# A change to a kernel

A Trainium2 kernel in raw Bass for eight cores. Each change is traced through the code before it is run; then its result is given, and at the end why.

## The inputs

From the reference program:

~~~python
kernel_name = 'mk_prb_d1_jaxref_1024_a22f3e'
def setup_inputs(seed: int = 0):
    np.random.seed(seed)
    _w = jnp.asarray
    def _L0_attn_setup():
        import jax, jax.numpy as jnp
        import numpy as np
        B, N, H = (4, 4096, 1024)
        NUM_HEADS = 16
        HEAD_DIM = H // NUM_HEADS
        EPS = 1e-05
        def _layernorm(x, g, b):
            mu = jnp.mean(x, axis=-1, keepdims=True)
            var = jnp.mean(jnp.square(x - mu), axis=-1, keepdims=True)
            return (x - mu) * jax.lax.rsqrt(var + EPS) * g + b
        key = jax.random.key(seed)
        ks = jax.random.split(key, 12)
        s = 0.02
        return {'x': jax.random.normal(ks[0], (B, N, H), dtype=jnp.float32), 'w_qkv': jax.random.normal(ks[1], (3 * H, H), dtype=jnp.float32) * s, 'b_qkv': jax.random.normal(ks[2], (3 * H,), dtype=jnp.float32) * s, 'w_g1': jax.random.normal(ks[3], (HEAD_DIM, H), dtype=jnp.float32) * s, 'b_g1': jax.random.normal(ks[4], (HEAD_DIM,), dtype=jnp.float32) * s, 'w_g2': jax.random.normal(ks[5], (H, HEAD_DIM), dtype=jnp.float32) * s, 'b_g2': jax.random.normal(ks[6], (H,), dtype=jnp.float32) * s, 'w_out': jax.random.normal(ks[7], (H, H), dtype=jnp.float32) * s, 'b_out': jax.random.normal(ks[8], (H,), dtype=jnp.float32) * s, 'ln_g': jnp.ones((H,), dtype=jnp.float32), 'ln_b': jnp.zeros((H,), dtype=jnp.float32)}
    _L0_attn_in = _L0_attn_setup()
    def _L0_ffn_setup():
        import jax, jax.numpy as jnp
        import numpy as np
        B, T, D, E, TOP_K = (4, 4096, 1024, 8, 2)
        CAPACITY_FACTOR = 1.5
        key = jax.random.key(seed)
        k1, k2, k3 = jax.random.split(key, 3)
        x = jax.random.normal(k1, (B, T, D), dtype=jnp.float32)
        Wr = jax.random.normal(k2, (E, D), dtype=jnp.float32) * 0.02
        We = jax.random.normal(k3, (E, D, D), dtype=jnp.float32) * 0.02
        return {'x': x, 'Wr': Wr, 'We': We}
    _L0_ffn_in = _L0_ffn_setup()
    _d = {
        "L0_attn_x": _L0_attn_in["x"],
        "L0_attn_w_qkv": _L0_attn_in["w_qkv"],
        "L0_attn_b_qkv": _L0_attn_in["b_qkv"],
        "L0_attn_w_g1": _L0_attn_in["w_g1"],
        "L0_attn_b_g1": _L0_attn_in["b_g1"],
        "L0_attn_w_g2": _L0_attn_in["w_g2"],
        "L0_attn_b_g2": _L0_attn_in["b_g2"],
        "L0_attn_w_out": _L0_attn_in["w_out"],
        "L0_attn_b_out": _L0_attn_in["b_out"],
        "L0_attn_ln_g": _L0_attn_in["ln_g"],
        "L0_attn_ln_b": _L0_attn_in["ln_b"],
        "L0_ffn_Wr": _L0_ffn_in["Wr"],
        "L0_ffn_We": _L0_ffn_in["We"],
    }
    _x0 = _d["L0_attn_x"]
    _d["L0_attn_x"] = jax.random.normal(jax.random.fold_in(jax.random.key(seed), 1), (8, 2048, 1024), dtype=_x0.dtype)
    del _x0
    return _d
~~~

## The kernel

This version passes the check below.

~~~python
import contextlib
import numpy as np
import concourse.bass as bass
import concourse.mybir as mybir
from concourse.bass_utils import run_bass_kernel_spmd
F32 = mybir.dt.float32
BF16 = mybir.dt.bfloat16
U32 = mybir.dt.uint32
I32 = mybir.dt.int32
AF = mybir.ActivationFunctionType
ALU = mybir.AluOpType
AX = mybir.AxisListType
T = 2048
D = 1024
HC = 8
NT = 16
NB = 4
E = 8
CAP = 769
ET = 7
SE = ET * 128
NSLOT = E * SE
NJE = E * ET
EPS = 1e-5
class Count:
    def __init__(self, sem):
        self.sem = sem
        self.n = 0
    def up(self, k):
        self.n += k
        return (self, self.n)
class Lane:
    def __init__(self, sem):
        self.count = Count(sem)
        self.steps = []
        self.passed = {}
    def after(self, *toks):
        for tok in toks:
            if tok is None:
                continue
            c, v = tok
            if self.passed.get(c, 0) < v:
                self.passed[c] = v
                self.steps.append((None, c, v))
    def run(self, make, *toks, sig=True):
        self.after(*toks)
        if not sig:
            self.steps.append((make, None, 0))
            return None
        self.steps.append((make, self.count, 1))
        return self.count.up(1)
    def move(self, slot, out, in_, *toks):
        self.after(*toks)
        self.steps.append((lambda eng: eng.dma_start(out=out, in_=in_), slot, 16))
        return slot.up(16)
    def play(self, eng):
        for make, c, v in self.steps:
            if make is None:
                eng.wait_ge(c.sem, v)
            elif c is None:
                make(eng)
            else:
                make(eng).then_inc(c.sem, v)
def build_nc():
    nc = bass.Bass("TRN2", target_bir_lowering=False)
    def din(n, s):
        return nc.dram_tensor(n, s, F32, kind="ExternalInput").ap()
    x_tm = din("x_tm", [T, D])
    wq_t = din("wq_t", [D, D])
    wk_t = din("wk_t", [D, D])
    wv_t = din("wv_t", [D, D])
    wo_t = din("wo_t", [D, D])
    wg1_t = din("wg1_t", [D, 64])
    wg2_t = din("wg2_t", [64, D])
    wr_t = din("wr_t", [D, E])
    we = din("we", [E, D, D])
    bq_d = din("bq_d", [128, HC])
    bk_d = din("bk_d", [128, HC])
    bg1_d = din("bg1_d", [64, 1])
    bg2_d = din("bg2_d", [128, HC])
    bv_d = din("bv_d", [128, D])
    bo_d = din("bo_d", [128, D])
    gam_d = din("gam", [128, HC])
    bet_d = din("bet", [128, HC])
    ltri_d = din("ltri", [128, 128])
    ident_d = din("ident", [128, 128])
    y = nc.dram_tensor("y", [T, D], F32, kind="ExternalOutput").ap()
    xn_d = nc.dram_tensor("xn_d", [T, D], BF16, kind="Internal").ap()
    tab_d = nc.dram_tensor("tab_d", [NSLOT + 128, 1], U32, kind="Internal").ap()
    eo_d = nc.dram_tensor("eo_d", [NSLOT + 128, D], BF16, kind="Internal").ap()
    with contextlib.ExitStack() as ctx:
        def sb(n, s, d):
            return ctx.enter_context(nc.sbuf_tensor(n, s, d))
        def counter(n):
            return Count(ctx.enter_context(nc.semaphore(n)))
        xnt = sb("xnt", [128, NT * D], BF16)
        vq = sb("vq", [128, NT * D], BF16)
        stage = sb("stage", [128, NT * D], BF16)
        wring = [sb(f"wr{i}", [128, HC * D], BF16) for i in range(3)]
        wlate = sb("wlate", [128, 2 * HC * D], BF16)
        wsl = [w[:] for w in wring] + [wlate[:, 0:HC * D], wlate[:, HC * D:2 * HC * D]]
        wv3 = [w.rearrange("p (c o) -> p c o", c=HC) for w in wsl]
        xnT = xnt[:].rearrange("p (c t) -> p c t", c=HC)
        zT = xnT
        v_sb = vq[:].rearrange("p (n d) -> p n d", n=NT)
        qT = vq[:].rearrange("p (c t) -> p c t", c=HC)
        def cut(region, at, n, d=BF16):
            k = 2 if d == F32 else 1
            a = region[:, at // 2: at // 2 + n * k]
            return a.bitcast(d) if d != BF16 else a
        KB = 1024
        xf = [cut(wlate, (16 + i * 4) * KB, D, F32) for i in range(4)]
        xhi = [cut(stage, i * 2 * KB, D) for i in range(4)]
        lo = [cut(stage, (8 + i * 2) * KB, D) for i in range(2)]
        xloT = [cut(stage, (12 + i * 2) * KB, D).rearrange("p (c k) -> p c k", c=HC)
                for i in range(2)]
        xnf = [cut(stage, (16 + i * 4) * KB, D, F32) for i in range(2)]
        xg = [cut(stage, i * 2 * KB, D) for i in range(4)]
        xgT = [cut(stage, (8 + i * 2) * KB, D).rearrange("p (c k) -> p c k", c=HC)
               for i in range(3)]
        eo = [cut(stage, (14 + i * 2) * KB, D) for i in range(3)]
        n_sb = [cut(stage, (20 + i * 2) * KB, D) for i in range(4)]
        gate = [cut(stage, (28 + i) * KB, 512) for i in range(2)]
        t1 = [cut(stage, (30 + i) * KB, 512) for i in range(2)]
        xb = [cut(vq, i * 4 * KB, D, F32) for i in range(5)]
        g0 = [cut(vq, (20 + i * 2) * KB, D) for i in range(2)]
        g1 = [cut(vq, (24 + i * 2) * KB, D) for i in range(2)]
        bo_sb = cut(vq, 28 * KB, D, F32)
        bv_sb = sb("bv_sb", [128, D], F32)
        gh = sb("gh", [64, T], BF16)
        wg1_sb = sb("wg1_sb", [128, HC, 64], BF16)
        wg2_sb = sb("wg2_sb", [64, D], BF16)
        wr_f = sb("wr_f", [128, HC, E], F32)
        wr_hl = sb("wr_hl", [128, HC, 2 * E], BF16)
        ident = sb("ident_sb", [128, 128], BF16)
        ltri = sb("ltri_sb", [128, 128], BF16)
        ones = sb("ones", [128, 128], BF16)
        bq_sb = sb("bq_sb", [128, HC], F32)
        bk_sb = sb("bk_sb", [128, HC], F32)
        bg1_sb = sb("bg1_sb", [64, 1], F32)
        bg2_sb = sb("bg2_sb", [128, HC], F32)
        gam_sb = sb("gam_sb", [128, HC], F32)
        bet_sb = sb("bet_sb", [128, HC], F32)
        eps_sb = sb("eps_sb", [128, 1], F32)
        half_sb = sb("half_sb", [128, 1], F32)
        bst = sb("bst", [128, 2, 2, 6], F32)
        mv = sb("mv", [128, 2, 2], F32)
        sd = sb("sd", [128, 2], F32)
        rs = sb("rs", [128, 2], F32)
        nmr = sb("nmr", [128, 2], F32)
        eT = [sb(f"eT{i}", [128, 512], BF16) for i in range(3)]
        e_sb = [sb(f"e_sb{i}", [128, 512], BF16) for i in range(2)]
        kv_sb = sb("kv_sb", [128, HC, 128], BF16)
        kacc = sb("kacc", [128, 128], F32)
        nm = sb("nm", [128, 32], F32)
        nb = sb("nb", [128, 32], F32)
        zs = sb("zs", [128, 32], F32)
        mn = sb("mn", [128, HC], F32)
        sbs = sb("sbs", [128, 32], F32)
        zw = sb("zw", [128, 4], F32)
        zt = sb("zt", [128, 1], F32)
        rz = sb("rz", [128, 1], F32)
        sr = sb("sr", [128, 4], F32)
        lr2 = sb("lr2", [128, NT, 2 * E], F32)
        lg = sb("lg", [128, NT, E], F32)
        mx = sb("mx", [128, NT, 8], F32)
        mi = sb("mi", [128, NT, 8], U32)
        ef = sb("ef", [128, 2, NT], F32)
        io_i = sb("io_i", [128, E], I32)
        io_f = sb("io_f", [128, E], F32)
        oh = sb("oh", [128, 2, NT * E], F32)
        hb = sb("hb", [128, NT * E], BF16)
        dd = sb("dd", [128, NT], F32)
        ex = sb("ex", [128, NT], F32)
        wt = sb("wt", [128, 2, NT], F32)
        ctmp = sb("ctmp", [128, 2, NT * E], F32)
        cpos = sb("cpos", [128, NT * E], F32)
        pos = sb("pos", [128, 2, NT], F32)
        over = sb("over", [128, 2, NT], F32)
        slot_f = sb("slot_f", [128, 2, NT], F32)
        away = sb("away", [128, 2, NT], F32)
        slot = sb("slot", [128, 2 * NT], U32)
        pz_i = sb("pz_i", [128, 2], I32)
        pz_f = sb("pz_f", [128, 2], F32)
        tid = sb("tid", [128, NT], I32)
        pos_i = sb("pos_i", [128, 2 * NT], I32)
        prow = sb("prow", [128, 2 * NT], I32)
        pcol = sb("pcol", [128, 2 * NT], I32)
        trow_f = sb("trow_f", [128, 2, NT], F32)
        tcol_f = sb("tcol_f", [128, 2, NT], F32)
        trow = sb("trow", [128, 2 * NT], U32)
        tabs = sb("tabs", [128, NJE], U32)
        tz = sb("tz", [128, NJE + 1], U32)
        with nc.psum_tensor("PS", [128, 4096], F32) as PS:
            bank = [PS[:, 512 * b: 512 * (b + 1)] for b in range(8)]
            bankh = [b.bitcast(BF16) for b in bank]
            btok = [None] * 8
            PE = Lane(ctx.enter_context(nc.semaphore("s_pe")))
            DV = Lane(ctx.enter_context(nc.semaphore("s_dv")))
            AC = Lane(ctx.enter_context(nc.semaphore("s_ac")))
            GP = Lane(ctx.enter_context(nc.semaphore("s_gp")))
            SP = Lane(ctx.enter_context(nc.semaphore("s_sp")))
            def mm(out, l, r, start, stop, *toks, sig=False):
                return PE.run(lambda e: e.matmul(out, l, r, start=start, stop=stop),
                              *toks, sig=sig)
            def tr(out, in_, *toks, sig=False):
                return PE.run(lambda e: e.transpose(out, in_, ident[:]), *toks, sig=sig)
            def act(out, in_, func, *toks, bias=0.0, scale=1.0, acc=None):
                if acc is None:
                    return AC.run(lambda e: e.activation(out, in_, func, bias=bias, scale=scale),
                                  *toks)
                return AC.run(lambda e: e.activation(out, in_, func, bias=bias, scale=scale,
                                                     accum_out=acc), *toks)
            def tcopy(lane, out, in_, *toks):
                if lane is AC:
                    return AC.run(lambda e: e.copy(out, in_), *toks)
                return lane.run(lambda e: e.tensor_copy(out, in_), *toks)
            def tt(lane, out, a, b, op, *toks):
                return lane.run(lambda e: e.tensor_tensor(out, a, b, op), *toks)
            def ts(lane, out, a, s1, op0, s2, op1, *toks):
                if op1 is None:
                    return lane.run(lambda e: e.tensor_scalar(out, a, s1, None, op0=op0), *toks)
                return lane.run(lambda e: e.tensor_scalar(out, a, s1, s2, op0=op0, op1=op1),
                                *toks)
            def stt(lane, out, a, s, b, op0, op1, *toks):
                return lane.run(lambda e: e.scalar_tensor_tensor(out, a, s, b, op0=op0, op1=op1),
                                *toks)
            def mset(lane, out, v, *toks):
                return lane.run(lambda e: e.memset(out, v), *toks)
            c_small = counter("c_small")
            c_smal2 = counter("c_smal2")
            c_x = [counter(f"c_x{i}") for i in range(4)]
            c_w = [counter(f"c_w{i}") for i in range(5)]
            c_wb = counter("c_wb")
            c_xd = [counter(f"c_xd{i}") for i in range(4)]
            def load_x(t, *toks):
                return SP.move(c_x[t % 4], xf[t % 4], x_tm[128 * t:128 * (t + 1), :], *toks)
            x_tok = {t: load_x(t) for t in range(4)}
            for dst, src in ((wr_f[:], wr_t.rearrange("(c p) e -> p c e", p=128)),
                             (bk_sb[:], bk_d), (bq_sb[:], bq_d), (bg1_sb[:], bg1_d),
                             (bg2_sb[:], bg2_d), (gam_sb[:], gam_d), (bet_sb[:], bet_d),
                             (bv_sb[:], bv_d)):
                t_small = AC.move(c_small, dst, src)
            mset(DV, eps_sb[:], EPS)
            mset(DV, half_sb[:], -0.5)
            mset(DV, ones[:], 1.0)
            t_const = mset(DV, kv_sb[:], 0.0)
            t_zero = AC.move(counter("c_zero"), eo_d[NSLOT:NSLOT + 128, :],
                             kv_sb[:].rearrange("p c k -> p (c k)"), t_const)
            GP.move(c_smal2, ident[:], ident_d)
            GP.move(c_smal2, ltri[:], ltri_d)
            tk = {}
            t_sm2 = GP.move(c_smal2, wr_hl[:, :, 0:E], wr_t.rearrange("(c p) e -> p c e", p=128))
            def w_half(slot, src, h, *toks):
                return GP.move(c_w[slot] if h == 0 else c_wb, wv3[slot][:, :, 512 * h:512 * (h + 1)],
                               src.rearrange("(c p) o -> p c o", p=128)[:, :, 512 * h:512 * (h + 1)],
                               *toks)
            def w_load(slot, src, *toks):
                return GP.move(c_w[slot], wv3[slot], src.rearrange("(c p) o -> p c o", p=128), *toks)
            t_wv = [w_half(0, wv_t, 0), w_half(0, wv_t, 1)]
            GP.run(lambda e: e.iota(io_i[:], [[1, E]], base=0, channel_multiplier=0))
            GP.run(lambda e: e.iota(pz_i[:], [[0, 2]], base=NSLOT, channel_multiplier=1))
            t_iota = GP.run(lambda e: e.iota(tid[:], [[128, NT]], base=0, channel_multiplier=1))
            t_tz = mset(GP, tz[:], 0)
            tk["tab0"] = SP.move(counter("c_tz"), tab_d.rearrange("(p j) o -> p (j o)", p=128),
                                 tz[:], t_tz)
            t_wk = w_load(1, wk_t)
            c_wg = counter("c_wg")
            GP.move(c_wg, wg1_sb[:], wg1_t.rearrange("(c p) o -> p c o", p=128))
            t_wg = GP.move(c_wg, wg2_sb[:], wg2_t)
            t_wq = w_load(2, wq_t)
            t_wrlo = tt(DV, wr_hl[:, :, E:2 * E], wr_f[:], wr_hl[:, :, 0:E], ALU.subtract,
                        t_small, t_sm2)
            tcopy(DV, io_f[:], io_i[:], t_iota)
            t_iof = tcopy(DV, pz_f[:], pz_i[:])
            stat = {}
            xnf_tok = {}
            hi_tok = {}
            lo_tok = {}
            evh = {}
            evl = {}
            trl = {}
            trh = {}
            xd_tok = {}
            rt = {}
            v_tok = {}
            def h_stats(t):
                s = t % 2
                b0 = DV.run(lambda e: e.bn_stats(bst[:, s, 0, :], xf[t % 4][:, 0:512]),
                            x_tok[t], stat.get(t - 2))
                b1 = DV.run(lambda e: e.bn_stats(bst[:, s, 1, :], xf[t % 4][:, 512:1024]))
                m = DV.run(lambda e: e.bn_aggr(mv[:, s, :], bst[:, s, :, :].rearrange(
                    "p a b -> p (a b)")), b1)
                q = act(sd[:, s:s + 1], mv[:, s, 1:2], AF.Sqrt, m, t_const,
                        bias=eps_sb[:, 0:1])
                r = DV.run(lambda e: e.reciprocal(rs[:, s:s + 1], sd[:, s:s + 1]), q)
                n = ts(DV, nmr[:, s:s + 1], mv[:, s, 0:1], rs[:, s:s + 1], ALU.mult,
                       -1.0, ALU.mult, r)
                xnf_tok[t] = act(xnf[s], xf[t % 4], AF.Identity, n, lo_tok.get(t - 2),
                                 bias=nmr[:, s:s + 1], scale=rs[:, s:s + 1])
                stat[t] = xnf_tok[t]
                if t + 4 < NT:
                    x_tok[t + 4] = load_x(t + 4, xnf_tok[t])
            def h_hi(t):
                hi_tok[t] = tcopy(DV, xhi[t % 4], xnf[t % 2], xnf_tok[t], trh.get(t - 4),
                                  lo_tok.get(t - 4), xd_tok.get(t - 4))
                lo_tok[t] = tt(GP, lo[t % 2], xnf[t % 2], xhi[t % 4], ALU.subtract,
                               hi_tok[t], trl.get(t - 2))
                xd_tok[t] = SP.move(c_xd[t % 4], xn_d[128 * t:128 * (t + 1), :], xhi[t % 4],
                                    hi_tok[t])
            def h_trans(t, src, b, dst, tok, after):
                for c in range(HC):
                    p = tr(bankh[b][:, 128 * c:128 * (c + 1)], src[:, 128 * c:128 * (c + 1)],
                           tok, btok[b], t_sm2, sig=(c == HC - 1))
                btok[b] = tcopy(DV, dst, bankh[b].rearrange("p (c k) -> p c k", c=HC), p, after)
                return p, btok[b]
            def h_v(t):
                for h in range(2):
                    b = 3 + 2 * (t % 2) + h
                    for c in range(HC):
                        p = mm(bank[b], xnT[:, c, 128 * t:128 * (t + 1)],
                               wv3[0][:, c, 512 * h:512 * (h + 1)], c == 0, c == HC - 1,
                               t_wv[h], evh[t], btok[b], sig=(c == HC - 1))
                    v_tok[t] = btok[b] = tcopy(AC, v_sb[:, t, 512 * h:512 * (h + 1)], bank[b], p)
            def h_router(t):
                lgt = bank[7][:, 16 * t:16 * (t + 1)]
                for c in range(HC):
                    mm(lgt, xnT[:, c, 128 * t:128 * (t + 1)], wr_hl[:, c, :], c == 0, False,
                       t_wrlo)
                for c in range(HC):
                    rt[t] = mm(lgt[:, 0:E], xloT[t % 2][:, c, :], wr_hl[:, c, 0:E], False,
                               c == HC - 1, evl[t], sig=(c == HC - 1))
            h_stats(0)
            for s in range(NT + 1):
                if s + 1 < NT:
                    h_stats(s + 1)
                if s < NT:
                    h_hi(s)
                if s >= 1:
                    trl[s - 1], evl[s - 1] = h_trans(s - 1, lo[(s - 1) % 2], 2, xloT[(s - 1) % 2],
                                                     lo_tok[s - 1], rt.get(s - 3))
                    h_v(s - 1)
                if s < NT:
                    trh[s], evh[s] = h_trans(s, xhi[s % 4], s % 2, xnT[:, :, 128 * s:128 * (s + 1)],
                                        hi_tok[s], None)
                if s >= 1:
                    h_router(s - 1)
            t_xnT = evh[NT - 1]
            t_head_pe = rt[NT - 1]
            t_head_lo = evl[NT - 1]
            route = []
            def piece(f):
                route.append(f)
            def r_logits():
                a = tcopy(DV, lr2[:].rearrange("p n e -> p (n e)"), bank[7][:, 0:256], rt[NT - 1])
                btok[7] = a
                tk["lg"] = tt(DV, lg[:], lr2[:, :, 0:E], lr2[:, :, E:2 * E], ALU.add, a)
            piece(r_logits)
            def r_top(lo_t, hi_t):
                def f():
                    for t in range(lo_t, hi_t):
                        tk["mx"] = DV.run(lambda e, t=t: e.max(mx[:, t, :], lg[:, t, :]), tk["lg"])
                    for t in range(lo_t, hi_t):
                        tk["mi"] = DV.run(lambda e, t=t: e.max_index(mi[:, t, :], mx[:, t, :],
                                                                     lg[:, t, :]), tk["mx"])
                return f
            for q in range(4):
                piece(r_top(4 * q, 4 * q + 4))
            def r_onehot():
                for k in range(2):
                    a = tcopy(DV, ef[:, k, :], mi[:, :, k], tk["mi"])
                    tk["oh"] = tt(DV, oh[:, k, :].rearrange("p (n e) -> p n e", e=E),
                                  ef[:, k, :].rearrange("p (n o) -> p n o", o=1).broadcast_to(
                                      [128, NT, E]),
                                  io_f[:].rearrange("p (o e) -> p o e", o=1).broadcast_to(
                                      [128, NT, E]), ALU.is_equal, a, t_iof)
                tk["hb"] = tt(DV, hb[:], oh[:, 0, :], oh[:, 1, :], ALU.add, tk["oh"])
                tk["dd"] = tt(DV, dd[:], mx[:, :, 1], mx[:, :, 0], ALU.subtract)
            piece(r_onehot)
            def r_count():
                mm(bank[7][:, 0:128], ltri[:], hb[:], True, False, tk["hb"], btok[7], t_const)
                for s in range(1, NT):
                    p = mm(bank[7][:, 8 * s:128], ones[:], hb[:, 0:128 - 8 * s], False, s == NT - 1,
                           sig=(s == NT - 1))
                e = act(ex[:], dd[:], AF.Exp, tk["dd"])
                btok[7] = tk["cp"] = tcopy(DV, cpos[:], bank[7][:, 0:128], p)
                a = ts(DV, wt[:, 0, :], ex[:], 1.0, ALU.add, None, None, e)
                a = DV.run(lambda e: e.reciprocal(wt[:, 0, :], wt[:, 0, :]), a)
                tk["wt"] = tt(DV, wt[:, 1, :], ex[:], wt[:, 0, :], ALU.mult, a)
            piece(r_count)
            def away_to(of, c, b):
                d = ts(DV, away[:], of[:], -1.0, ALU.mult, pz_f[:, 0:1], ALU.add, c, t_iof)
                d = tt(DV, away[:], away[:], over[:], ALU.mult, d, b)
                tk["aw"] = tt(DV, of[:], of[:], away[:], ALU.add, d)
                return of[:]
            def r_table():
                p3 = "p k n -> p (k n)"
                a = tcopy(DV, pos_i[:], pos[:].rearrange(p3), tk["pos"])
                b = DV.run(lambda e: e.tensor_single_scalar(pcol[:], pos_i[:], 7,
                                                            ALU.arith_shift_right), a)
                a = DV.run(lambda e: e.tensor_single_scalar(prow[:], pos_i[:], 127,
                                                            ALU.bitwise_and), a)
                a = tcopy(DV, trow_f[:].rearrange(p3), prow[:], a)
                b = tcopy(DV, tcol_f[:].rearrange(p3), pcol[:], b)
                b = stt(DV, tcol_f[:], ef[:], float(ET), tcol_f[:], ALU.mult, ALU.add, b)
                a = stt(DV, trow_f[:], trow_f[:], float(NJE), tcol_f[:], ALU.mult, ALU.add, a, b)
                tk["ti"] = tcopy(DV, trow[:], away_to(trow_f, a, tk["ov"]).rearrange(p3), tk["aw"])
            def r_slots():
                for k in range(2):
                    tk["ct"] = tt(DV, ctmp[:, k, :], oh[:, k, :], cpos[:], ALU.mult, tk["cp"])
                a = DV.run(lambda e: e.reduce_sum(
                    pos[:].rearrange("p k n -> p (k n)"),
                    ctmp[:].rearrange("p k (n e) -> p (k n) e", e=E), axis=AX.X), tk["ct"])
                tk["pos"] = a
                b = tk["ov"] = ts(DV, over[:], pos[:], float(CAP), ALU.is_ge, None, None, a)
                c = stt(DV, slot_f[:], ef[:], float(SE), pos[:], ALU.mult, ALU.add)
                tk["si"] = tcopy(DV, slot[:], away_to(slot_f, c, b).rearrange("p k n -> p (k n)"),
                                 tk["aw"])
            piece(r_slots)
            c_sc = counter("c_sc")
            def r_scatter():
                t_tab0 = tk["tab0"]
                for t in range(NT):
                    for k in range(2):
                        GP.after(tk["ti"], t_tab0)
                        col = k * NT + t
                        GP.steps.append((lambda e, t=t, col=col: e.indirect_dma_start(
                            out=tab_d, out_offset=bass.IndirectOffsetOnAxis(
                                ap=trow[:, col:col + 1], axis=0),
                            in_=tid[:, t:t + 1].bitcast(U32), in_offset=None), c_sc, 16))
                        tk["sc"] = c_sc.up(16)
                tk["tab"] = SP.move(counter("c_tab"), tabs[:],
                                    tab_d[0:NSLOT, :].rearrange("(p j) o -> p (j o)", p=128),
                                    tk["sc"])
            piece(r_table)
            piece(r_scatter)
            t_v = v_tok[NT - 1]
            NJ = HC * NB
            nb_tok = {}
            ex_tok = {}
            et_tok = {}
            kv_pe = {}
            kf_tok = {}
            for b in range(8):
                pass
            def k_proj(j):
                ch, b = j // NB, j % NB
                bk = j % 3
                for c in range(HC):
                    p = mm(bank[bk], wv3[1][:, c, 128 * ch:128 * (ch + 1)],
                           xnT[:, c, 512 * b:512 * (b + 1)], c == 0, c == HC - 1,
                           t_wk, t_xnT, btok[bk], sig=(c == HC - 1))
                a = DV.run(lambda e: e.tensor_reduce(nm[:, j:j + 1], bank[bk], AX.X, ALU.max,
                                                     negate=True), p)
                nb_tok[j] = ts(DV, nb[:, j:j + 1], nm[:, j:j + 1], bk_sb[:, ch:ch + 1],
                               ALU.subtract, bk_sb[:, ch:ch + 1], ALU.add, a, t_small)
                ex_tok[j] = act(eT[j % 3][:], bank[bk], AF.Exp, nb_tok[j], kv_tr.get(j - 3),
                                bias=nb[:, j:j + 1], acc=zs[:, j:j + 1])
                btok[bk] = ex_tok[j]
            kv_tr = {}
            def k_trans(j):
                bk = 3 + j % 2
                for i in range(4):
                    p = tr(bankh[bk][:, 128 * i:128 * (i + 1)], eT[j % 3][:, 128 * i:128 * (i + 1)],
                           ex_tok[j], btok[bk], sig=(i == 3))
                kv_tr[j] = p
                et_tok[j] = btok[bk] = tcopy(DV, e_sb[j % 2][:], bankh[bk][:, 0:512], p,
                                             kv_pe.get(j - 2))
            def k_kv(j):
                ch, b = j // NB, j % NB
                bk = 5 + ch % 2
                for i in range(4):
                    p = mm(bank[bk][:, 128 * b:128 * (b + 1)], e_sb[j % 2][:, 128 * i:128 * (i + 1)],
                           v_sb[:, 4 * b + i, 128 * ch:128 * (ch + 1)], i == 0, i == 3,
                           et_tok[j], t_v, btok[bk] if b == 0 else None, sig=(i == 3))
                kv_pe[j] = p
                if b == NB - 1:
                    k_final(ch, bk, p)
            def k_final(ch, bk, p):
                q = slice(NB * ch, NB * ch + NB)
                a = DV.run(lambda e: e.tensor_reduce(mn[:, ch:ch + 1], nm[:, q], AX.X, ALU.min),
                           kf_tok.get(ch - 1))
                s = act(sbs[:, q], nm[:, q], AF.Exp, a, bias=mn[:, ch:ch + 1], scale=-1.0)
                a = tt(DV, zw[:], sbs[:, q], zs[:, q], ALU.mult, s)
                a = DV.run(lambda e: e.reduce_sum(zt[:], zw[:], axis=AX.X), a)
                a = DV.run(lambda e: e.reciprocal(rz[:], zt[:]), a)
                a = ts(DV, sr[:], sbs[:, q], rz[:, 0:1], ALU.mult, None, None, a)
                a = ts(DV, kacc[:], bank[bk][:, 0:128], sr[:, 0:1], ALU.mult, None, None, a, p)
                for b in range(1, NB):
                    a = stt(DV, kacc[:], bank[bk][:, 128 * b:128 * (b + 1)], sr[:, b:b + 1],
                            kacc[:], ALU.mult, ALU.add, a)
                btok[bk] = a
                for h in range(2):
                    r = slice(64 * h, 64 * h + 64)
                    kf_tok[ch] = tt(DV, kv_sb[r, ch, r], kacc[r, r],
                                    bv_sb[r, 128 * ch + 64 * h:128 * ch + 64 * h + 64], ALU.add,
                                    a, t_zero, t_small)
            for j in range(NJ + 3):
                if j < NJ:
                    k_proj(j)
                if 2 <= j < NJ + 2:
                    k_trans(j - 2)
                if j >= 3:
                    k_kv(j - 3)
                if route and j >= 1:
                    route.pop(0)()
            t_kv = kf_tok[HC - 1]
            q_tok = {}
            for j in range(NJ):
                oc, b = j // NB, j % NB
                bk = j % 4
                for c in range(HC):
                    p = mm(bank[bk], wv3[2][:, c, 128 * oc:128 * (oc + 1)],
                           xnT[:, c, 512 * b:512 * (b + 1)], c == 0, c == HC - 1,
                           t_wq, btok[bk], sig=(c == HC - 1))
                q_tok[j] = btok[bk] = act(qT[:, oc, 512 * b:512 * (b + 1)], bank[bk], AF.Silu, p,
                                          bias=bq_sb[:, oc:oc + 1])
            t_q = q_tok[NJ - 1]
            g_tok = {}
            for b in range(NB):
                bk = 4 + b % 2
                for c in range(HC):
                    p = mm(bank[bk][0:64, :], wg1_sb[:, c, :], xnT[:, c, 512 * b:512 * (b + 1)],
                           c == 0, c == HC - 1, t_wg, btok[bk], sig=(c == HC - 1))
                g_tok[b] = btok[bk] = ts(DV, gh[:, 512 * b:512 * (b + 1)], bank[bk][0:64, :],
                                         bg1_sb[:, 0:1], ALU.add, None, None, p, t_small)
            t_xn_free = p
            t_we = {}
            we_free = {}
            def load_we(e, slot, *toks):
                t_we[e] = w_load(slot, we[e:e + 1, :, :].rearrange("e a b -> (e a) b"), *toks)
            wslot = {}
            order = [3, 4, 0, 1, 2]
            for e in range(E):
                wslot[e] = order[e % 5]
            load_we(0, 3)
            load_we(1, 4, stat[NT - 1])
            load_we(2, 0, v_tok[NT - 1])
            load_we(3, 1, kv_pe[NJ - 1])
            load_we(4, 2, t_xn_free)
            n_tok = {}
            ntr = {}
            at_stat = {}
            z_tok = None
            gi = 0
            zsig = {}
            zmul = {}
            def a_out(t):
                b, i, s = t // 4, t % 4, t % 2
                for h in range(2):
                    bk = 2 * s + h
                    for c in range(4):
                        ch = 4 * h + c
                        p = mm(bank[bk][:, 128 * c:128 * (c + 1)], qT[:, ch, 128 * t:128 * (t + 1)],
                               kv_sb[:, ch, :], True, True, t_q, t_kv, btok[bk], sig=(c == 3))
                    m = DV.run(lambda e, h=h, bk=bk: e.bn_stats(bst[:, s, h, :], bank[bk]), p)
                m = DV.run(lambda e: e.bn_aggr(mv[:, s, :], bst[:, s, :, :].rearrange(
                    "p a b -> p (a b)")), m, at_stat.get(t - 2))
                a = ts(DV, sd[:, s:s + 1], mv[:, s, 1:2], EPS, ALU.add, None, None, m)
                r = tt(GP, rs[:, s:s + 1], sd[:, s:s + 1], half_sb[:], ALU.pow, a)
                n = ts(DV, nmr[:, s:s + 1], mv[:, s, 0:1], rs[:, s:s + 1], ALU.mult,
                       -1.0, ALU.mult, r)
                n_tok[t] = act(n_sb[i], PS[:, 1024 * s:1024 * (s + 1)], AF.Identity, n,
                               ntr.get(b - 1), lo_tok[NT - 1], t_head_pe, bias=nmr[:, s:s + 1], scale=rs[:, s:s + 1])
                at_stat[t] = n_tok[t]
                btok[2 * s] = btok[2 * s + 1] = n_tok[t]
                return p
            for b in range(NB):
                for i in range(4):
                    t_qfree = a_out(4 * b + i)
                for c in range(HC):
                    bk = 4 + gi % 2
                    g2 = gi % 2
                    p = mm(bank[bk], wg2_sb[0:64, 128 * c:128 * (c + 1)],
                           gh[:, 512 * b:512 * (b + 1)], True, True, g_tok[NB - 1], btok[bk],
                           sig=True)
                    zsig[gi] = btok[bk] = act(gate[g2], bank[bk], AF.Sigmoid, p, zmul.get(gi - 2),
                                              bias=bg2_sb[:, c:c + 1])
                    bk = 6 + gi % 2
                    for i in range(4):
                        p = tr(bankh[bk][:, 128 * i:128 * (i + 1)], n_sb[i][:, 128 * c:128 * (c + 1)],
                               n_tok[4 * b + i], btok[bk], sig=(i == 3))
                    ntr[b] = p
                    btok[bk] = ts(DV, t1[g2], bankh[bk][:, 0:512], gam_sb[:, c:c + 1], ALU.mult,
                                  bet_sb[:, c:c + 1], ALU.add, p, zmul.get(gi - 2))
                    zmul[gi] = tt(DV, zT[:, c, 512 * b:512 * (b + 1)], t1[g2], gate[g2], ALU.mult,
                                  btok[bk], zsig[gi], t_xn_free)
                    gi += 1
            t_z = zmul[gi - 1]
            c_xg = [counter(f"c_xg{i}") for i in range(4)]
            c_eo = [counter(f"c_eo{i}") for i in range(3)]
            xg_tok = {}
            xtr = {}
            xgt_tok = {}
            mo_pe = {}
            eo_tok = {}
            st_tok = {}
            def row0(j):
                return (j // ET) * SE + (j % ET) * 128
            def m_load(j):
                GP.after(tk["tab"], xtr.get(j - 4), *[xd_tok[t] for t in range(NT - 4, NT)])
                GP.steps.append((lambda e: e.indirect_dma_start(
                    out=xg[j % 4], out_offset=None, in_=xn_d,
                    in_offset=bass.IndirectOffsetOnAxis(ap=tabs[:, j:j + 1], axis=0)),
                    c_xg[j % 4], 16))
                xg_tok[j] = c_xg[j % 4].up(16)
            def m_trans(j):
                bk = j % 2
                for c in range(HC):
                    p = tr(bankh[bk][:, 128 * c:128 * (c + 1)], xg[j % 4][:, 128 * c:128 * (c + 1)],
                           xg_tok[j], btok[bk], sig=(c == HC - 1))
                xtr[j] = p
                xgt_tok[j] = btok[bk] = tcopy(AC, xgT[j % 3],
                                              bankh[bk].rearrange("p (c k) -> p c k", c=HC), p,
                                              mo_pe.get(j - 3))
            def m_out(j):
                e = j // ET
                for h in range(2):
                    bk = 2 + 2 * (j % 3) + h
                    for c in range(HC):
                        p = mm(bank[bk], xgT[j % 3][:, c, :],
                               wv3[wslot[e]][:, c, 512 * h:512 * (h + 1)], c == 0, c == HC - 1,
                               t_we[e], xgt_tok[j], btok[bk], sig=(c == HC - 1))
                    lane = DV if h == 0 else AC
                    eo_tok[(j, h)] = btok[bk] = tcopy(lane, eo[j % 3][:, 512 * h:512 * (h + 1)],
                                                      bank[bk], p, st_tok.get(j - 3))
                mo_pe[j] = p
                st_tok[j] = SP.move(c_eo[j % 3], eo_d[row0(j):row0(j) + 128, :], eo[j % 3],
                                    eo_tok[(j, 0)], eo_tok[(j, 1)])
                if j % ET == ET - 1:
                    if e + 5 < E:
                        load_we(e + 5, wslot[e], p)
                    elif e + 5 == E:
                        tk["wo_slot"] = wslot[e]
                        tk["wo"] = w_load(wslot[e], wo_t, p)
            for j in range(4):
                m_load(j)
            m_trans(0)
            for j in range(NJE):
                if j + 1 < NJE:
                    m_trans(j + 1)
                if j + 4 < NJE:
                    m_load(j + 4)
                m_out(j)
            t_st = [st_tok[NJE - 1], st_tok[NJE - 2], st_tok[NJE - 3]]
            c_xb = [counter(f"c_xb{i}") for i in range(5)]
            c_g0 = [counter(f"c_g0{i}") for i in range(2)]
            c_g1 = [counter(f"c_g1{i}") for i in range(2)]
            c_y = [counter(f"c_y{i}") for i in range(5)]
            t_bo = SP.move(counter("c_bo"), bo_sb, bo_d, t_qfree)
            xb_tok = {}
            xo_tok = {}
            ga = {}
            gb = {}
            r1 = {}
            y_tok = {}
            fin = {}
            def gather(done, dst, col, *toks):
                GP.after(*toks)
                GP.steps.append((lambda e: e.indirect_dma_start(
                    out=dst, out_offset=None, in_=eo_d,
                    in_offset=bass.IndirectOffsetOnAxis(ap=slot[:, col:col + 1], axis=0)),
                    done, 16))
                return done.up(16)
            def o_fetch(t):
                xb_tok[t] = SP.move(c_xb[t % 5], xb[t % 5], x_tm[128 * t:128 * (t + 1), :],
                                    t_qfree, y_tok.get(t - 5))
                ga[t] = gather(c_g0[t % 2], g0[t % 2], t, t_qfree, tk["si"], t_zero, *t_st,
                               r1.get((t - 2, 0)))
                gb[t] = gather(c_g1[t % 2], g1[t % 2], NT + t, r1.get((t - 2, 1)))
                xo_tok[t] = tt(GP, xb[t % 5], xb[t % 5], bo_sb, ALU.add, xb_tok[t], t_bo)
            def o_sum(t):
                a = stt(DV, xb[t % 5], g0[t % 2], wt[:, 0, t:t + 1], xb[t % 5], ALU.mult, ALU.add,
                        ga[t], xo_tok[t], tk["wt"])
                r1[(t, 0)] = a
                r1[(t, 1)] = stt(DV, xb[t % 5], g1[t % 2], wt[:, 1, t:t + 1], xb[t % 5], ALU.mult,
                                 ALU.add, gb[t], a)
            o_fetch(0)
            o_fetch(1)
            for t in range(NT):
                o_sum(t)
                if t + 2 < NT:
                    o_fetch(t + 2)
                s = t % 4
                for h in range(2):
                    bk = 2 * s + h
                    for c in range(HC):
                        p = mm(bank[bk], zT[:, c, 128 * t:128 * (t + 1)],
                               wv3[tk["wo_slot"]][:, c, 512 * h:512 * (h + 1)], c == 0, c == HC - 1,
                               tk["wo"], t_z, btok[bk], sig=(c == HC - 1))
                a = tt(DV, xb[t % 5], PS[:, 1024 * s:1024 * (s + 1)], xb[t % 5], ALU.add,
                       p, r1[(t, 1)])
                btok[2 * s] = btok[2 * s + 1] = a
                y_tok[t] = AC.move(c_y[t % 5], y[128 * t:128 * (t + 1), :], xb[t % 5], a)
            for t in range(NT - 5, NT):
                AC.after(y_tok[t])
            with nc.Block() as block:
                @block.tensor
                def _(eng):
                    PE.play(eng)
                @block.vector
                def _(eng):
                    DV.play(eng)
                @block.scalar
                def _(eng):
                    AC.play(eng)
                @block.sync
                def _(eng):
                    SP.play(eng)
                @block.gpsimd
                def _(eng):
                    GP.play(eng)
    return nc
_NC_CACHE = None
def kernel(L0_attn_x, L0_attn_w_qkv, L0_attn_b_qkv, L0_attn_w_g1, L0_attn_b_g1,
           L0_attn_w_g2, L0_attn_b_g2, L0_attn_w_out, L0_attn_b_out, L0_attn_ln_g,
           L0_attn_ln_b, L0_ffn_Wr, L0_ffn_We):
    global _NC_CACHE
    def f(a):
        return np.asarray(a, np.float32)
    def tr(a):
        return np.ascontiguousarray(f(a).T)
    def cols(a):
        return np.ascontiguousarray(f(a).reshape(HC, 128).T)
    def rows(a):
        return np.ascontiguousarray(np.broadcast_to(f(a)[None, :], (128, D)))
    x = f(L0_attn_x)
    w_qkv = f(L0_attn_w_qkv)
    b_qkv = f(L0_attn_b_qkv)
    shared = {
        "wq_t": tr(w_qkv[0:D]),
        "wk_t": tr(w_qkv[D:2 * D]),
        "wv_t": tr(w_qkv[2 * D:3 * D]),
        "wg1_t": tr(L0_attn_w_g1),
        "wg2_t": tr(L0_attn_w_g2),
        "wo_t": tr(L0_attn_w_out),
        "wr_t": tr(L0_ffn_Wr),
        "we": np.ascontiguousarray(f(L0_ffn_We)),
        "bq_d": cols(b_qkv[0:D]),
        "bk_d": cols(b_qkv[D:2 * D]),
        "bv_d": rows(b_qkv[2 * D:3 * D]),
        "bg1_d": np.ascontiguousarray(f(L0_attn_b_g1)[:, None]),
        "bg2_d": cols(L0_attn_b_g2),
        "bo_d": rows(L0_attn_b_out),
        "gam": cols(L0_attn_ln_g),
        "bet": cols(L0_attn_ln_b),
        "ltri": np.triu(np.ones((128, 128), np.float32), 1),
        "ident": np.eye(128, dtype=np.float32),
    }
    in_maps = []
    for b in range(8):
        m = dict(shared)
        m["x_tm"] = np.ascontiguousarray(x[b])
        in_maps.append(m)
    if _NC_CACHE is None:
        _NC_CACHE = build_nc()
    res = run_bass_kernel_spmd(_NC_CACHE, in_maps, core_ids=list(range(8)))
    return np.stack([np.asarray(r["y"], np.float32) for r in res.results], axis=0)
~~~

## The check

Each version is built for the chip and then run in the instruction-level simulator with its race detector on. The run must end, and the outputs must be finite and agree with the reference within bounds. A version can fail by a data race, a semaphore race, a deadlock, NaN or inf, wrong values, a read of memory that it has not written, or a refusal by the build. The simulator fills memory that was never written with NaN and refuses most reads of bytes that still belong to an earlier tile.

## Change 1, to the kernel above

~~~diff
--- before.py
+++ after.py
@@ -53,10 +53,33 @@
         self.after(*toks)
         self.steps.append((lambda eng: eng.dma_start(out=out, in_=in_), slot, 16))
         return slot.up(16)
-    def play(self, eng):
+    @contextlib.contextmanager
+    def when(self, key, floor):
+        outer, known, at = self.steps, dict(self.passed), {}
+        self.steps = []
+        yield
         for make, c, v in self.steps:
+            if make is not None and c is not None:
+                at[c] = at.get(c, 0) + v
+        skip = [(c, c.n - k, k) for c, k in at.items()]
+        outer.append((("when", key, floor, self.steps, skip), None, 0))
+        self.steps = outer
+        self.passed = known
+    def play(self, eng, steps=None, vals=None):
+        for make, c, v in (self.steps if steps is None else steps):
             if make is None:
                 eng.wait_ge(c.sem, v)
+            elif isinstance(make, tuple) and make[0] == "read":
+                vals = [eng.value_load(make[1][0:1, k:k + 1]) for k in range(E)]
+            elif isinstance(make, tuple):
+                _, key, floor, body, skip = make
+                with eng.If(vals[key] > floor):
+                    self.play(eng, body, vals)
+                with eng.Else():
+                    for d, base, k in skip:
+                        if base > 0:
+                            eng.wait_ge(d.sem, base)
+                        eng.sem_inc(d.sem, k)
             elif c is None:
                 make(eng)
             else:
@@ -191,6 +214,7 @@
         trow = sb("trow", [128, 2 * NT], U32)
         tabs = sb("tabs", [128, NJE], U32)
         tz = sb("tz", [128, NJE + 1], U32)
+        cnt_i = sb("cnt_i", [128, E], I32)
         with nc.psum_tensor("PS", [128, 4096], F32) as PS:
             bank = [PS[:, 512 * b: 512 * (b + 1)] for b in range(8)]
             bankh = [b.bitcast(BF16) for b in bank]
@@ -383,7 +407,11 @@
                     p = mm(bank[7][:, 8 * s:128], ones[:], hb[:, 0:128 - 8 * s], False, s == NT - 1,
                            sig=(s == NT - 1))
                 e = act(ex[:], dd[:], AF.Exp, tk["dd"])
-                btok[7] = tk["cp"] = tcopy(DV, cpos[:], bank[7][:, 0:128], p)
+                for s in range(NT):
+                    q = mm(bank[7][:, 128:128 + E], ones[:], hb[:, 8 * s:8 * s + 8], s == 0,
+                           s == NT - 1, sig=(s == NT - 1))
+                tk["cp"] = tcopy(DV, cpos[:], bank[7][:, 0:128], p)
+                btok[7] = tk["cnt"] = tcopy(DV, cnt_i[:], bank[7][:, 128:128 + E], q)
                 a = ts(DV, wt[:, 0, :], ex[:], 1.0, ALU.add, None, None, e)
                 a = DV.run(lambda e: e.reciprocal(wt[:, 0, :], wt[:, 0, :]), a)
                 tk["wt"] = tt(DV, wt[:, 1, :], ex[:], wt[:, 0, :], ALU.mult, a)
@@ -597,14 +625,42 @@
             st_tok = {}
             def row0(j):
                 return (j // ET) * SE + (j % ET) * 128
+            lanes = (PE, DV, AC, GP, SP)
+            for lane in lanes:
+                lane.after(tk["cnt"])
+                lane.steps.append((("read", cnt_i), None, 0))
+            SURE = 4
+            @contextlib.contextmanager
+            def tile(j, *on):
+                with contextlib.ExitStack() as st:
+                    if j % ET >= SURE:
+                        for lane in on:
+                            st.enter_context(lane.when(j // ET, 128 * (j % ET)))
+                    yield
             def m_load(j):
+                with tile(j, GP):
+                    m_load_now(j)
+            def m_trans(j):
+                with tile(j, PE, AC):
+                    m_trans_now(j)
+            def m_out(j):
+                with tile(j, PE, DV, AC, SP):
+                    p = m_out_now(j)
+                e = j // ET
+                if j % ET == ET - 1:
+                    if e + 5 < E:
+                        load_we(e + 5, wslot[e], p)
+                    elif e + 5 == E:
+                        tk["wo_slot"] = wslot[e]
+                        tk["wo"] = w_load(wslot[e], wo_t, p)
+            def m_load_now(j):
                 GP.after(tk["tab"], xtr.get(j - 4), *[xd_tok[t] for t in range(NT - 4, NT)])
                 GP.steps.append((lambda e: e.indirect_dma_start(
                     out=xg[j % 4], out_offset=None, in_=xn_d,
                     in_offset=bass.IndirectOffsetOnAxis(ap=tabs[:, j:j + 1], axis=0)),
                     c_xg[j % 4], 16))
                 xg_tok[j] = c_xg[j % 4].up(16)
-            def m_trans(j):
+            def m_trans_now(j):
                 bk = j % 2
                 for c in range(HC):
                     p = tr(bankh[bk][:, 128 * c:128 * (c + 1)], xg[j % 4][:, 128 * c:128 * (c + 1)],
@@ -613,7 +669,7 @@
                 xgt_tok[j] = btok[bk] = tcopy(AC, xgT[j % 3],
                                               bankh[bk].rearrange("p (c k) -> p c k", c=HC), p,
                                               mo_pe.get(j - 3))
-            def m_out(j):
+            def m_out_now(j):
                 e = j // ET
                 for h in range(2):
                     bk = 2 + 2 * (j % 3) + h
@@ -627,12 +683,7 @@
                 mo_pe[j] = p
                 st_tok[j] = SP.move(c_eo[j % 3], eo_d[row0(j):row0(j) + 128, :], eo[j % 3],
                                     eo_tok[(j, 0)], eo_tok[(j, 1)])
-                if j % ET == ET - 1:
-                    if e + 5 < E:
-                        load_we(e + 5, wslot[e], p)
-                    elif e + 5 == E:
-                        tk["wo_slot"] = wslot[e]
-                        tk["wo"] = w_load(wslot[e], wo_t, p)
+                return p
             for j in range(4):
                 m_load(j)
             m_trans(0)
~~~

### Trace

1. The diff, in order.
- `Lane.when` collects a body, totals its increments per counter, stores skip entries `(c, c.n - k, k)` and restores `passed`. `play` gains a "read" step and an If/Else pair.
- `cnt_i` [128, 8] I32 is added: 32 bytes per partition.
- `r_count` adds 16 matmuls into bank 7, columns 128 to 135, with token `q`. `cpos` is still copied after `p`; a second copy goes to `cnt_i`, and `btok[7]` moves to it.
- All five lanes wait on `tk["cnt"]` and load 8 values.
- `m_load`, `m_trans` and `m_out` are wrapped for `j % 7 >= 4`; the weight loads move outside the condition.

2. Counts. Is the count matmul correct? `ones` is [128,128] and `hb[:, 8*s:8*s+8]` is [128,8], so the output is [128,8], the width of `bank[7][:, 128:136]`. `hb` is laid out `(n e)`, so s = 0 takes columns 0 to 7 and s = 15 takes 120 to 127. Every partition gets each expert's total over 2048 tokens. The sums are small integers, exact in fp32, and the copy converts them to I32. The DVE copy writes `cnt_i` in SBUF, which is legal.

3. Floors. Tile 4 runs for count > 512, tile 5 for > 640, tile 6 for > 768. CAP is 769, so slot 768 is used exactly when count >= 769, which is > 768. Overflowing slots are diverted to rows from NSLOT, zeroed by `t_zero`. A skipped tile therefore leaves only `eo_d` rows that no slot names. Tiles 0 to 3 always run. This closes.

4. Skip arithmetic. `m_out(4)`: the PE body signals once per h, so k = 2 and base = PE.n - 2, the value before the body. DV has k = 1, AC has k = 1, SP has c_eo[1] with k = 16 and base 16 (from j = 1). `m_load(4)`: c_xg[0], base 16, k = 16. All lanes exit before anything else is recorded, and each body touches only its own counters, so no base is off. Each Else waits for base before adding, so its increment cannot overtake an earlier completion on that counter.

5. Could a token from a skipped tile hide an earlier access? Bank 2 + 2*(j%3) + h is always evicted by DV for h = 0 and AC for h = 1; banks 0 and 1 always by AC. A skipped eviction's token is reached only after all earlier increments of that lane, so the last real eviction is covered. `xtr` and `mo_pe` are both PE tokens and cover all earlier PE work, hence xg[j%4] and xgT[j%3]. For `st_tok`, the SP skip waits for the slot's previous store, so eo[j%3] is free. The three final `t_st` tokens cover every store. No hole appears.

6. Waits learned within a body. `known = dict(self.passed)` is copied before, and `self.passed = known` follows, so a wait inside a conditional is issued again later. Table and `xd_tok` waits were issued by unconditional loads 0 to 3 first. Weight loads: `load_we(5, 3, p)` is outside, and p is reached on either branch after earlier PE work; it exists because `m_out_now` returns it. Both branches agree across lanes because they compare the same eight values.

7. Semaphore ordering and deadlock. With tile 4 skipped, PE skips `xg_tok[4]`, yet c_xg[0]'s added 16 came from GP itself, and GP later issues load 8, so those increments are ordered. If tile 4 runs, PE's wait precedes `xtr[4]`, which load 8 awaits. Else waits refer only to increments already issued by the same lane, so no cycle arises. `cnt_i` is read only after `tk["cnt"]` in every lane, including GP and SP, and it lies in SBUF.

8. Bank 7 in `r_count`. The old order was: 16 matmuls, `p` on the last, then the DV copy of `bank[7][:, 0:128]`, with the next PE use guarded by `btok[7]`. Now PE issues right after `p`:
`q = mm(bank[7][:, 128:128 + E], ones[:], hb[:, 8 * s:8 * s + 8], s == 0, ...)`
with no token. If `p` is s_pe = N, then `q` is N+1. DV runs
`tk["cp"] = tcopy(DV, cpos[:], bank[7][:, 0:128], p)`,
waiting only for N. Does anything hold DV until N+1 or hold PE until the copy ends? DV's earlier work in this piece is `hb` and `dd`; PE already waited for `hb`, and `dd` is one small subtract, with the first 16 matmuls in between. The `ex` activation is on AC and DV waits for it only later. The wait for N+1 belongs to the `cnt_i` copy, after the `cpos` copy. Nothing holds either side.

9. Does the disjoint column range save it? Columns 0 to 127 are bytes 0 to 511 of the 2 KiB bank, and 128 to 135 are bytes 512 to 543: no byte is shared. Both accesses cover all four quadrants, however. The Trainium skill's PSUM page says a TensorE write and a VectorE read in one bank and quadrant at once collide even on disjoint columns, with an error and wrong data for the reader. When N is posted, PE goes straight to 16 more matmuls while DV starts a 128-column read, so the overlap is likely in practice and unordered in any case.

10. Do the data survive otherwise? The `start` at s = 0 clears the bank's written-bits, not data, and the first group is complete by in-order matmuls. The values in columns 0 to 127 would stand, so no value fault precedes the conflict.

11. Other evictions of accumulating banks: `k_final` reads bank 5 + ch%2 while PE works in the other; `a_out` alternates pairs 0/1 and 2/3. Those keep the engines apart by bank; `r_count` now does not.

12. Weighing. The branch machinery, floors and skip increments hold. The fault met first is the unordered pair in bank 7: the `cpos` read on DV against the count matmuls on PE, existing on every schedule because no wait links them. The remaining doubt is whether the detector judges by bank rather than by byte, and whether the builder takes the If/Else form. The forecast is a race report for a PSUM bank conflict.

Verdict before the run: it fails with a data race (chance of passing: 30 in 100).

### Result

The version failed with a data race.

~~~text
PsumBankConflict: PSUM bank conflict (core 0): DVE READ(PS) and the earlier PE WRITE(PS) both use PSUM bank 7, partitions 0-31, and nothing orders them: the earlier instruction is PE instruction #908 and engine DVE is only synchronized with PE instructions through #892.
Prior Instruction I-1061 :  PE Matmult out=[dt.float32@PS_set+3712:[[4096, 128], [1, 8]]] in=[dt.bfloat16@hb_set+120:[[128, 128], [1, 8]], dt.bfloat16@ones_set:[[128, 128], [1, 128]]] start_tensor_calc=False stop_tensor_calc=True tile_size=(128, 128) tile_position=(0, 0)  update:S[s_pe]++1
Current Instruction I-4695 : DVE TensorCopy out=[dt.float32@cpos_set:[[128, 128], [1, 128]]] in=[dt.float32@PS_set+3584:[[4096, 128], [1, 128]]]  update:S[s_dv]++1
~~~

## Trying a fix

Steps 8 and 9 found this fault. PE #908 is the last count matmul, writing `PS_set+3712`; the DVE read at `+3584` is the `cpos` copy, synchronized only through #892, token `p`. The copy has to wait for `q`; it precedes the `cnt_i` copy.

~~~diff
--- before.py
+++ after.py
@@ -411,5 +411,5 @@
                     q = mm(bank[7][:, 128:128 + E], ones[:], hb[:, 8 * s:8 * s + 8], s == 0,
                            s == NT - 1, sig=(s == NT - 1))
-                tk["cp"] = tcopy(DV, cpos[:], bank[7][:, 0:128], p)
+                tk["cp"] = tcopy(DV, cpos[:], bank[7][:, 0:128], q)
                 btok[7] = tk["cnt"] = tcopy(DV, cnt_i[:], bank[7][:, 128:128 + E], q)
                 a = ts(DV, wt[:, 0, :], ex[:], 1.0, ALU.add, None, None, e)
~~~

Token `q` follows both matmul groups, so neither copy can meet a PE write, and `btok[7]` guards the next use. The second group's start clears bits, not the values for `cpos`. No count or space changes, and PE waits for nothing new, so no cycle arises. The remaining risk is the conditional tiles, which the first fault may have hidden: the detector must accept the increments in the Else arms. Their bases and orders close by recount. Chance of passing: 80 in 100.

The patched version stopped with an error in the simulator.

~~~text
RuntimeError: Attempt to update semaphore #126 c_xg0 but it's being used by a software dma
~~~

### A second try, on top of the first

The run got past the bank 7 report, so the first cause held; a second fault that it hid now shows. `m_load_now` gives `c_xg[j % 4]` to an indirect DMA issued on GP, a software DMA. For j = 4 GP's Else waits `c_xg[0]` for base 16, then runs `eng.sem_inc(d.sem, k)` with k = 16: an engine update of a semaphore that a software DMA owns, which is refused. The change's skip line set it off. The missing 16 has to come from a DMA on the same queue. `c_eo` on SP has the same shape, though the message names only software DMAs; it is mended too. Each such counter gets its own four-byte cell, filled from `x_tm`, and the Else waits for base + k, so no transfer stays in flight.

~~~diff
--- before.py
+++ after.py
@@ -27,4 +27,5 @@
         self.sem = sem
         self.n = 0
+        self.pad = None
     def up(self, k):
         self.n += k
@@ -80,5 +81,9 @@
                         if base > 0:
                             eng.wait_ge(d.sem, base)
-                        eng.sem_inc(d.sem, k)
+                        if d.pad is None:
+                            eng.sem_inc(d.sem, k)
+                        else:
+                            eng.dma_start(out=d.pad[0], in_=d.pad[1]).then_inc(d.sem, k)
+                            eng.wait_ge(d.sem, base + k)
             elif c is None:
                 make(eng)
@@ -216,4 +221,5 @@
         tz = sb("tz", [128, NJE + 1], U32)
         cnt_i = sb("cnt_i", [128, E], I32)
+        pads = sb("pads", [1, 7], F32)
         with nc.psum_tensor("PS", [128, 4096], F32) as PS:
             bank = [PS[:, 512 * b: 512 * (b + 1)] for b in range(8)]
@@ -618,4 +624,6 @@
             c_xg = [counter(f"c_xg{i}") for i in range(4)]
             c_eo = [counter(f"c_eo{i}") for i in range(3)]
+            for i, c in enumerate(c_xg + c_eo):
+                c.pad = (pads[0:1, i:i + 1], x_tm[0:1, 0:1])
             xg_tok = {}
             xtr = {}
~~~

Only DMAs now raise `c_xg` and `c_eo`, and both arms add the same 16. Two fillers on one cell are ordered by the waits, the cells are disjoint, and `x_tm` is only read. The added waits depend on the lane's own transfers, so they form no cycle; `pads` takes 28 bytes. The remaining risk is the first full run of the skip arms: the engine counters `s_pe`, `s_dv` and `s_ac` are still raised by `sem_inc`, and the detector has not yet judged them. Chance of passing: 70 in 100.

The patched version passed the check.

The run confirms both orders, the `q` wait and the fillers, in the simulator; the patched version was not run on a chip. It cures both faults. It gives up running on past a skip: GP and SP issue a four-byte DMA and wait for it. "The missing 16 has to come from a DMA on the same queue" is too strong: the message demands no such thing. No run showed `c_eo` refused, so that hunk is not proven.

## Why change 1 failed

The Trainium skill's PSUM page gives the first rule: a TensorE write and a VectorE read of one bank and quadrant must be ordered, even on disjoint columns. Before the change, no PE write to bank 7 followed `p` before one that waited for `btok[7]`, the `cpos` copy itself.

The second rule comes from the simulator's refusal: an engine may not update a semaphore that a software DMA uses. Before the change, only the indirect DMAs raised `c_xg`; the Else arm's `eng.sem_inc(d.sem, k)` broke that.

A chip would be exposed to the first fault too: the page gives error 1004 and mostly wrong data for the reader when the two overlap. Overlap is likely here, but not run. For the second fault only the simulator's refusal is shown; what a chip does with such an increment was not run.

The trace in hindsight. Steps 8 and 9 decided the first fault. One detail of step 8 is false: `hb` and `dd` are not in this piece but in `r_onehot`, the piece before, and the main loop puts `k_proj(7)`, `k_trans(5)` and `k_kv(4)` between that piece and `r_count`. None of the DVE work recorded there waits for `q`, so the conclusion of step 8 stands.

The first result settles the doubt in step 12 whether the detector judges by bank: it does. The If/Else form did not stop the build.

Step 12's "skip increments hold" is false for `c_xg`. The totals in step 4 are right, k = 2 for PE in `m_out(4)` and base 16 for c_eo[1] and c_xg[0], but steps 4 and 7 let GP add its 16 with `sem_inc` and did not ask whether a semaphore used by a software DMA may be raised so. The run after the first try refused it. The patched version passed with `sem_inc` kept for the PE, DV and AC counters.

To carry over. When a second matmul group is added to the same bank and quadrants of PSUM as a group that another engine evicts, check that the eviction also waits for the last matmul of the new group, or that the new group waits for the eviction; disjoint columns do not separate them. When a skipped branch makes up a count, check also who owns the semaphore: one that a software DMA uses may not be raised by an engine's increment.
